# A change to a kernel

A Trainium2 kernel in raw Bass. Each change is traced through the code before it is run; then its result is given, and at the end why.

## The inputs

From the reference program:

~~~python
kernel_name = 'mk_decoder_preln_d4_seqx_r8_1126f1'
~~~

The reference program's inputs, by name, type and shape:

~~~text
x: float32 [32, 128, 128]
ctx_1024: float32 [32, 128, 128]
L0_attn_Wq: float32 [128, 128]
L0_attn_Wk: float32 [128, 128]
L0_attn_Wv: float32 [128, 128]
L0_attn_Wo: float32 [128, 128]
L0_attn_bo: float32 [128]
L0_attn_Aq: float32 [16, 128]
L0_attn_Bq: float32 [128, 16]
L0_attn_Ak: float32 [16, 128]
L0_attn_Bk: float32 [128, 16]
L0_attn_Av: float32 [16, 128]
L0_attn_Bv: float32 [128, 16]
L0_attn_Ao: float32 [16, 128]
L0_attn_Bo: float32 [128, 16]
L0_xattn_wq: float32 [128, 128]
L0_xattn_bq: float32 [128]
L0_xattn_wk: float32 [128, 128]
L0_xattn_bk: float32 [128]
L0_xattn_wv: float32 [128, 128]
L0_xattn_bv: float32 [128]
L0_xattn_wo: float32 [128, 128]
L0_xattn_bo: float32 [128]
L0_ffn_phi_w: float32 [2048, 128]
L0_ffn_phi_b: float32 [2048]
L0_ffn_expert_w: float32 [64, 128, 128]
L0_ffn_expert_b: float32 [64, 128]
L1_attn_Wq: float32 [128, 128]
L1_attn_Wk: float32 [128, 128]
L1_attn_Wv: float32 [128, 128]
L1_attn_conv_q: float32 [128, 4]
L1_attn_conv_k: float32 [128, 4]
L1_attn_conv_v: float32 [128, 4]
L1_attn_W_init: float32 [1, 16, 8, 8]
L1_attn_ln_gamma: float32 [8]
L1_attn_ln_beta: float32 [8]
L1_attn_Wg: float32 [128, 128]
L1_attn_Wo: float32 [128, 128]
L1_xattn_Wq: float32 [128, 1024]
L1_xattn_bq: float32 [1024]
L1_xattn_Wk: float32 [128, 1024]
L1_xattn_bk: float32 [1024]
L1_xattn_Wv: float32 [128, 1024]
L1_xattn_bv: float32 [1024]
L1_xattn_Wf: float32 [1024, 128]
L1_xattn_bf: float32 [128]
L1_ffn_weight: float32 [128, 128]
L1_ffn_bias: float32 [128]
L2_attn_w_qkv: float32 [384, 128]
L2_attn_w_out: float32 [128, 128]
L2_xattn_Wq: float32 [128, 128]
L2_xattn_bq: float32 [128]
L2_xattn_Wk: float32 [128, 128]
L2_xattn_bk: float32 [128]
L2_xattn_Wv: float32 [128, 128]
L2_xattn_bv: float32 [128]
L2_xattn_Wo: float32 [128, 128]
L2_xattn_bo: float32 [128]
L2_ffn_router_w: float32 [32, 128]
L2_ffn_router_bias: float32 [32]
L2_ffn_gate_w: float32 [32, 128, 128]
L2_ffn_up_w: float32 [32, 128, 128]
L2_ffn_down_w: float32 [32, 128, 128]
L2_ffn_sgate_w: float32 [512, 128]
L2_ffn_sup_w: float32 [512, 128]
L2_ffn_sdown_w: float32 [128, 512]
L3_attn_w_q: float32 [16, 64, 128]
L3_attn_w_k: float32 [16, 64, 128]
L3_attn_w_v: float32 [16, 64, 128]
L3_attn_w_o: float32 [128, 1024]
L3_xattn_Wi_w: float32 [8, 384]
L3_xattn_Wi_b: float32 [8]
L3_xattn_Wf_w: float32 [8, 384]
L3_xattn_Wf_b: float32 [8]
L3_xattn_gn_w: float32 [128]
L3_xattn_gn_b: float32 [128]
L3_ffn_ln1_w: float32 [128]
L3_ffn_ln1_b: float32 [128]
L3_ffn_ln2_w: float32 [128]
L3_ffn_ln2_b: float32 [128]
L3_ffn_w_qkv: float32 [128, 384]
L3_ffn_b_qkv: float32 [384]
L3_ffn_w_o: float32 [128, 128]
L3_ffn_b_o: float32 [128]
L3_ffn_w_gate: float32 [128, 8]
L3_ffn_w1: float32 [8, 128, 512]
L3_ffn_b1: float32 [8, 512]
L3_ffn_w2: float32 [8, 512, 128]
L3_ffn_b2: float32 [8, 128]
~~~

## The kernel

This version passes the check below. Parts that the changes do not touch are left out, as marked.

~~~python
from contextlib import ExitStack
import numpy as np
import concourse.bass as bass
from concourse import mybir
F32 = mybir.dt.float32
I32 = mybir.dt.int32
ALU = mybir.AluOpType
ACT = mybir.ActivationFunctionType
AXX = mybir.AxisListType.X
P = 128
NB = 32
DM = 128
# ... lines 13 to 25 left out
def wait(eng, sem, value):
    if isinstance(value, int) and value <= 0:
        return
    eng.wait_ge(sem, value)
# ... lines 30 to 50 left out
class Sems:
    def __init__(self, nc, ctx, n):
        self.nc = nc
        self.pool = [ctx.enter_context(nc.semaphore(f"stage_sem_{i}")) for i in range(n)]
# ... lines 55 to 89 left out
class Consts:
# ... lines 91 to 94 left out
    def __init__(self, nc, ctx):
        self.tile = ctx.enter_context(nc.sbuf_tensor("const_tile", [P, sum(self.PARTS.values())], F32))
# ... lines 97 to 181 left out
def head_attention(nc, C, sems, tag, *, src, dest, wq, wk, wv, wo, out_bias, ctx_dram=None, q_bias=None, k_bias=None,
                   affine=None, sink=None, beside=None):
    with ExitStack() as x:
# ... lines 185 to 205 left out
        with nc.Block() as block:
            @block.sync
            def _(sp):
                if beside is not None:
                    beside(sp)
                for b in range(0 if ctx_dram is None else NB):
# ... lines 212 to 214 left out
            def _(pool):
# ... lines 216 to 236 left out
                def step(b):
# ... lines 238 to 245 left out
                    if sink is not None and span(b - 2):
# ... lines 247 to 250 left out
            def _(pe):
# ... lines 252 to 266 left out
                def project(b):
# ... lines 268 to 270 left out
                    if ctx_dram is not None:
                        wait(pe, ctx_in[b % 4], 16 * (b // 4 + 1))
                    kv = xnT[:, b % 2, :] if ctx_dram is None else ctxT[:, b % 4, :]
# ... lines 274 to 372 left out
            def _(act):
# ... lines 374 to 382 left out
                def copy_qk(b):
# ... lines 384 to 386 left out
                    if q_bias is None:
# ... lines 388 to 392 left out
                def copy_normed(b):
                    wait(act, qkv_mm, b - 1)
                    wait(act, xnt_mm, b + 1)
                    if affine is None:
# ... lines 397 to 488 left out
    C.l0x_dram = {n: nc.dram_tensor(f"l0x_dram_{n}", (P, NB, DM) if n[1] == "p" else (NB, P, DM), F32,
                                    kind="Internal").ap() for n in ("qn", "vn", "on", "vp")}
# ... lines 491 to 534 left out
        on = sb("on", [P, 8, DM])
# ... lines 536 to 950 left out
def combine_slots(nc, C, sems, tag, X, XT, phiX, val):
    TOK, CH, RING = 256, 16, 3
# ... lines 953 to 1115 left out
def stage_l0_ffn(nc, C, sems, d, X):
    with ExitStack() as x:
# ... lines 1118 to 1121 left out
        with ExitStack() as y:
            sy = lambda n, shape: y.enter_context(nc.sbuf_tensor(f"l0f_{n}", shape, F32))
# ... lines 1124 to 1696 left out
def wide_head_attention(nc, C, sems, tag, X, wq, wk, wv, wf, scale, out_bias=None, ctx_dram=None,
                        q_bias=None, k_bias=None):
    with ExitStack() as x:
# ... lines 1700 to 1721 left out
        kv = xnT if ctx_dram is None else ctxT
        with nc.Block() as block:
            @block.sync
            def _(sp):
# ... lines 1726 to 1728 left out
                if ctx_dram is not None:
                    each(sp, load_ctx)
            @block.gpsimd
            def _(pool):
# ... lines 1733 to 1739 left out
                def step(b, s, tail, head, front):
# ... lines 1741 to 1746 left out
                    if front and ahead(b) and out_bias is not None:
# ... lines 1748 to 1753 left out
                if out_bias is not None:
# ... lines 1755 to 1758 left out
            def _(pe):
# ... lines 1760 to 1772 left out
                def project_k(b, s, n):
                    if ctx_dram is not None:
# ... lines 1775 to 1844 left out
            def _(dve):
# ... lines 1846 to 1851 left out
                def copy_keys(b, s, n):
                    wait(dve, s_mm, count(b, 2, -2))
                    wait(dve, k_mm, count(b, 2, n + 1))
                    if k_bias is None:
# ... lines 1856 to 1874 left out
                def add(b):
                    wait(dve, y_mm, count(b, 1, 1))
                    if out_bias is not None:
                        wait(dve, biased, count(b, 1, 1))
                    nc.vector.tensor_tensor(tile_of(X, b), tile_of(X, b), TO[:, 0:P], ALU.add).then_inc(x_done, 1)
                def step(b, s, tail, head, front):
# ... lines 1881 to 1889 left out
                    if front and q_bias is not None:
# ... lines 1891 to 1910 left out
                if q_bias is not None:
# ... lines 1912 to 1917 left out
            def _(act):
# ... lines 1919 to 1945 left out
                def step(b, s, tail, head, front):
# ... lines 1947 to 1951 left out
                    if front and q_bias is None:
# ... lines 1953 to 1957 left out
                    if front and q_bias is None:
# ... lines 1959 to 1977 left out
                if q_bias is None:
# ... lines 1979 to 2065 left out
    def wait(self):
        self.eng.wait_ge(self.done, self.steps)
# ... lines 2068 to 2117 left out
def turn_all(nc, C, sems, tag, src, dst, affine=None):
    with ExitStack() as x:
        T = [x.enter_context(nc.psum_tensor(f"{tag}_T{i}", [P, 512], F32)) for i in range(2)]
        t_mm, t_done = sems(2)
        with nc.Block() as block:
# ... lines 2123 to 2130 left out
            def _(act):
                for g in range(NB // 4):
                    act.wait_ge(t_mm, g + 1)
                    if affine is None:
# ... lines 2135 to 2160 left out
def quantise(nc, dve, chain, v, m, r, t):
    n = v.shape[1]
    blocks = lambda a: a.rearrange("p (c k) -> p c k", k=32)
# ... lines 2164 to 2167 left out
    step(nc.vector.tensor_reduce, m, blocks(v), AXX, ALU.max, True)
    step(nc.vector.tensor_scalar, m, m, 1 / 7.5, 1e-30, ALU.mult, ALU.max)
    step(nc.vector.reciprocal, r, m)
    step(nc.vector.tensor_tensor, blocks(y), blocks(v), bcast_in(r, 32), ALU.mult)
# ... lines 2172 to 2184 left out
    step(nc.vector.tensor_tensor, blocks(v), blocks(v), bcast_in(m, 32), ALU.mult)
def stage_l1_ffn(nc, C, sems, d, X):
    with ExitStack() as x:
# ... lines 2188 to 2193 left out
        CH = 8 * DM
# ... lines 2195 to 2226 left out
def route(nc, C, sems, tag, XT, wr, bias, share, experts, k, sel):
    n = NB * experts
    with ExitStack() as x:
# ... lines 2230 to 2238 left out
        with nc.Block() as block:
# ... lines 2240 to 2245 left out
            def _(dve):
# ... lines 2247 to 2251 left out
                for i in range(banks):
                    b0, b1 = i * per, min(NB, (i + 1) * per)
                    logits = L[i][:, 0:(b1 - b0) * experts].rearrange("p (b e) -> p b e", e=experts)
                    if bias is None:
# ... lines 2256 to 2277 left out
                b_ = cum2 if a is cum else cum
# ... lines 2279 to 2292 left out
def experts_sum(nc, C, sems, tag, X, XT, share, n_experts, chunks, w1, wu, w2, b1=None, beside=None):
    units = n_experts * chunks
    GROUPS = NB // 4
    with ExitStack() as x:
# ... lines 2297 to 2302 left out
        with nc.Block() as block:
            @block.tensor
            def _(pe):
                def up(i, n):
# ... lines 2307 to 2309 left out
                    if wu is not None:
# ... lines 2311 to 2329 left out
            def _(act):
                if wu is None:
                    act.sem_inc(h_done, 2)
                def hidden(i, n):
                    act.wait_ge(u_mm, i * units + (n + 1))
                    if wu is None:
# ... lines 2336 to 2345 left out
            def _(pool):
                pool.sem_inc(down_mm, 2)
                pool.sem_inc(x_done, 2)
                if beside is not None:
                    beside(pool)
            @block.vector
            def _(dve):
                if wu is not None:
# ... lines 2354 to 2368 left out
                for i in range(GROUPS):
                    for n in range(units):
                        if wu is not None:
# ... lines 2372 to 2377 left out
ROW = P + 2
I32 = mybir.dt.int32
def assign_rows(nc, C, sems, tag, XN, sel, share, experts, k, XS, idx, owner):
    n = NB * experts
    with ExitStack() as x:
        sb = lambda nm, shape: x.enter_context(nc.sbuf_tensor(f"{tag}_{nm}", shape, F32))
        pos, cum, cum2 = [sb(nm, [P, NB, experts]) for nm in ("pos", "cum", "cum2")]
        blocks, run, run2 = [sb(nm, [P, 1, experts]) for nm in ("blocks", "run", "run2")]
# ... lines 2386 to 2398 left out
        with nc.Block() as block:
            @block.vector
            def _(dve):
# ... lines 2402 to 2412 left out
                step(nc.vector.tensor_reduce, blocks[:, 0, :], larger[:, :, :], AXX, ALU.add)
                ends = running(nc, chain, blocks, run, run2, ALU.add)[:, 0, :]
                step(nc.vector.tensor_tensor, first[:, :], ends, blocks[:, 0, :], ALU.subtract)
# ... lines 2416 to 2426 left out
                chosen = cum2 if nth is cum else cum
                for i in range(k):
# ... lines 2429 to 2433 left out
                    step(nc.vector.tensor_reduce, XS[:, :, i, P + 1], chosen[:, :, :], AXX, ALU.add)
                step(nc.vector.tensor_copy, idx[:, :, :], rows[:, :, :])
                step(nc.vector.scalar_tensor_tensor, XS[:, :, :, P].bitcast(I32), bcast_in(C.steps, k), float(k),
# ... lines 2437 to 2453 left out
            def _(act):
                for b in range(NB):
                    nc.scalar.copy(XS[:, b, :, 0:P], bcast_mid(tile_of(XN, b), k)).then_inc(copied, 1)
        sems.clear()
def expert_blocks(nc, C, sems, tag, Xs, Ys, weights, owner, k, blocks, chunks, gated, out, affine=None):
    width = weights.shape[2]
    with ExitStack() as x:
# ... lines 2461 to 2473 left out
        with nc.Block() as block:
            @block.sync
            def _(sp):
                def rows(g):
                    for s in range(4):
                        wait(sp, out[s], 16 * (g - 5))
                    sp.dma_start(xb[:, 4 * (g % 6):4 * (g % 6) + 4, :],
                                 Xs[512 * g:512 * g + 512].rearrange("(j p) c -> p j c", p=P)).then_inc(x_in[g % 6], 16)
# ... lines 2482 to 2488 left out
                for j in range(1, blocks):
                    weights_of(j)
                    if j % 4 == 0 and j // 4 + 1 < blocks // 4:
                        rows(j // 4 + 1)
            @block.tensor
            def _(pe):
# ... lines 2495 to 2512 left out
                for j in range(-2, blocks):
                    if j + 2 < blocks:
                        turn(j + 2)
                    if 0 <= j + 1 < blocks:
# ... lines 2517 to 2520 left out
            def _(act):
                def copy_turned(j):
                    wait(act, xt_mm, j + 1)
                    wait(act, u_mm, j - 1)
                    if affine is None:
                        nc.scalar.copy(xT[:, j % 2, :], T[j % 2][:, 0:P]).then_inc(xt_done, 1)
                    else:
                        nc.scalar.activation(xT[:, j % 2, :], T[j % 2][:, 0:P], ACT.Identity, bias=affine[1],
                                             scale=affine[0]).then_inc(xt_done, 1)
                def gate(j):
                    wait(act, u_mm, j + 1)
                    if gated:
                        wait(act, h_done, j - 1)
                        nc.scalar.activation(sg[:, j % 2, :], G[j % 2][:, 0:P], ACT.Silu).then_inc(silu_done, 1)
                    else:
                        wait(act, y_mm, j - 1)
                        for c in range(chunks):
                            ins = nc.scalar.activation(h[:, j % 2, c * P:(c + 1) * P], G[j % 2][:, c * P:(c + 1) * P],
                                                       ACT.Gelu_apprx_tanh,
                                                       bias=W[:, j % 8, 2 * chunks * P + c:2 * chunks * P + c + 1])
                        ins.then_inc(h_done, 1)
                for j in range(-2, blocks):
                    if j + 2 < blocks:
                        copy_turned(j + 2)
                    if 0 <= j + 1 < blocks:
                        gate(j + 1)
            @block.vector
            def _(dve):
                def product(j):
                    wait(dve, silu_done, j + 1)
                    wait(dve, y_mm, j - 1)
                    nc.vector.tensor_tensor(h[:, j % 2, :], sg[:, j % 2, :], G[j % 2][:, P:2 * P], ALU.mult).then_inc(h_done, 1)
                def weigh(j):
                    wait(dve, y_mm, j + 1)
                    wait(dve, out[j % 4], 16 * (j // 4))
                    nc.vector.tensor_scalar(ys[:, j % 4, :], Y[j % 2][:, 0:P], slot(j)[:, P + 1:P + 2], None,
                                            ALU.mult).then_inc(y_done, 1)
                for j in range(-1, blocks):
                    if gated and j + 1 < blocks:
                        product(j + 1)
                    if j >= 0:
                        weigh(j)
            @block.gpsimd
            def _(pool):
                for j in range(blocks):
                    wait(pool, y_done, j + 1)
                    pool.indirect_dma_start(Ys[:, :], bass.IndirectOffsetOnAxis(slot(j)[:, P:P + 1].bitcast(I32), 0), ys[:, j % 4, :], None,
                                            bounds_check=NB * P * k - 1, oob_is_err=False).then_inc(out[j % 4], 16)
                for s in range(4):
                    pool.wait_ge(out[s], 16 * (blocks // 4))
        sems.clear()
def add_rows(nc, C, sems, tag, Ys, X, k):
    GROUPS = NB // 4
    with ExitStack() as x:
        y = x.enter_context(nc.sbuf_tensor(f"{tag}_y", [P, 8, k, P], F32))
        y0, y1, summed, x_done = sems(4)
        y_in = [y0, y1]
        with nc.Block() as block:
            @block.sync
            def _(sp):
                for g in range(GROUPS):
                    wait(sp, x_done, g - 1)
                    src = Ys[512 * k * g:512 * k * (g + 1)].rearrange("(b p i) c -> p b (i c)", p=P, i=k)
                    sp.dma_start(y[:, 4 * (g % 2):4 * (g % 2) + 4, :, :].rearrange("p b i c -> p b (i c)"),
                                 src).then_inc(y_in[g % 2], 16)
            @block.vector
            def _(dve):
                done = 0
                for g in range(GROUPS):
                    dve.wait_ge(y_in[g % 2], 16 * (g // 2 + 1))
                    part = y[:, 4 * (g % 2):4 * (g % 2) + 4, :, :]
                    left = k
                    while left > 1:
                        half = left // 2
                        nc.vector.tensor_tensor(part[:, :, 0:half, :], part[:, :, 0:half, :], part[:, :, half:left, :],
                                                ALU.add).then_inc(summed, 1)
                        done, left = done + 1, half
                        dve.wait_ge(summed, done)
                    dst = X[:, g * 512:(g + 1) * 512].rearrange("p (b c) -> p b c", b=4)
                    nc.vector.tensor_tensor(dst, dst, part[:, :, 0, :], ALU.add).then_inc(x_done, 1)
        sems.clear()
def rows_in_dram(nc, tag, k, blocks):
    return [nc.dram_tensor(f"{tag}_{n}", shape, F32, kind="Internal").ap()
            for n, shape in (("sorted", (blocks * P, ROW)), ("results", (NB * P * k, P)))]
def clear_rows(pool, blank, k, cleared):
# ... lines 2606 to 2614 stand in the diff
def stage_l2_ffn(nc, C, sems, d, X):
    E, SHARED, K = 32, 4, 4
    BLOCKS = NB * K + E
    Xs, Ys = rows_in_dram(nc, "l2f", K, BLOCKS)
    with ExitStack() as x:
        sb = lambda n, shape: x.enter_context(nc.sbuf_tensor(f"l2f_{n}", shape, F32))
        owner = x.enter_context(nc.sbuf_tensor("l2f_owner", [1, 2 * P], I32))
        scattered, blank_in = C.l2f_scattered, C.blank_in
        with ExitStack() as y:
            sy = lambda n, shape: y.enter_context(nc.sbuf_tensor(f"l2f_{n}", shape, F32))
            XS = sy("XS", [P, NB, K, ROW])
            XT = sy("XT", [P, NB * DM])
            share, sel = [sy(n, [P, NB, E]) for n in ("share", "sel")]
            all_one = sy("all_one", [P, NB, SHARED])
            wr = sy("wr", [P, E])
            rb = sy("rb", [P, E])
            blank = sy("blank", [P, ROW])
            idx = y.enter_context(nc.sbuf_tensor("l2f_idx", [P, K, NB], I32))
            wg, wu, wd = [sy(n, [P, SHARED, DM]) for n in ("wg", "wu", "wd")]
            w_in, ones_done, cleared = sems(3)
            with nc.Block() as block:
                @block.sync
                def _(sp):
                    sp.dma_start(wr[:, :], d["l2f_wr"]).then_inc(w_in, 16)
                    sp.dma_start(rb[:, :], row_bcast(d["l2f_rb"], E)).then_inc(w_in, 16)
                    for w, n in ((wg, "l2f_wg"), (wu, "l2f_wu"), (wd, "l2f_wd")):
                        sp.dma_start(w[:, :, :], d[n]).then_inc(w_in, 16)
                    sp.wait_ge(cleared, 2)
                    sp.dma_start(Xs.rearrange("(j p) c -> p j c", p=P), bcast_mid(blank[:, :], BLOCKS)).then_inc(blank_in, 16)
                    sp.wait_ge(w_in, 5 * 16)
                @block.gpsimd
                def _(pool):
                    clear_rows(pool, blank, K, cleared)
                    pool.memset(all_one[:, :, :], 1.0).then_inc(ones_done, 1)
            sems.clear()
            with nc.sbuf_tensor("l2f_XN", [P, NB * DM], F32) as XN:
                normalise_all(nc, C, sems, "l2f_n", X, XN)
                turn_all(nc, C, sems, "l2f_t", XN, XT)
                route(nc, C, sems, "l2f_r", XT, wr[:, :], rb[:, :], share[:, :, :], E, K, sel[:, :, :])
# ... lines 2654 to 2660 stand in the diff
def stage_l3_ffn(nc, C, sems, d, X):
    E, CH, K = 8, 4, 2
    BLOCKS = NB * K + E
    Xs, Ys = rows_in_dram(nc, "l3f", K, BLOCKS)
    with ExitStack() as x:
        sb = lambda n, shape: x.enter_context(nc.sbuf_tensor(f"l3f_{n}", shape, F32))
        H = sb("H", [P, NB * DM])
        v = sb("v", [P, 7])
        bo = sb("bo", [P, DM])
        bv = sb("bv", [P, P])
        wg = sb("wg", [P, E])
        b2 = sb("b2", [E, DM])
        blank = sb("blank", [P, ROW])
        owner = x.enter_context(nc.sbuf_tensor("l3f_owner", [1, 2 * P], I32))
        normalise_all(nc, C, sems, "l3f_u", X, H)
        with ExitStack() as y:
            w = y.enter_context(nc.sbuf_tensor("l3f_w", [P, 4, DM], F32))
            w_in, wide_done, b_mm, b_done, cleared = sems(5)
            with nc.psum_tensor("l3f_pb", [P, 512], F32) as pb, nc.Block() as block:
                @block.sync
                def _(sp):
                    sp.dma_start(w[:, :, :], d["l3f_w"]).then_inc(w_in, 16)
                    sp.dma_start(v[:, :], d["l3f_v"]).then_inc(w_in, 16)
                    sp.dma_start(bo[:, :], d["l3f_bo"].to_broadcast([P, DM])).then_inc(w_in, 16)
                    for t, n in ((wg[:, :], "wg"), (b2[:, :], "b2")):
                        sp.dma_start(t, d["l3f_" + n]).then_inc(C.experts_in, 16)
                    sp.wait_ge(cleared, 2)
                    sp.dma_start(Xs.rearrange("(j p) c -> p j c", p=P), bcast_mid(blank[:, :], BLOCKS)).then_inc(C.experts_in, 16)
                @block.gpsimd
                def _(pool):
                    clear_rows(pool, blank, K, cleared)
                @block.tensor
                def _(pe):
                    pe.wait_ge(wide_done, 1)
                    nc.tensor.matmul(pb[:, 0:DM], bv[:, :], w[:, 3, :], start=True, stop=True).then_inc(b_mm, 1)
                @block.vector
                def _(dve):
                    dve.wait_ge(w_in, 48)
                    nc.vector.tensor_copy(bv[:, :], v[:, 6:7].to_broadcast([P, P])).then_inc(wide_done, 1)
                    dve.wait_ge(b_mm, 1)
                    nc.vector.tensor_tensor(bo[:, :], bo[:, :], pb[:, 0:DM], ALU.add).then_inc(b_done, 1)
            sems.clear()
            head_attention(nc, C, sems, "l3f", src=H, dest=H, wq=w[:, 0, :], wk=w[:, 1, :], wv=w[:, 2, :],
                           wo=w[:, 3, :], out_bias=bo[:, :], q_bias=v[:, 4:5], k_bias=v[:, 5:6],
                           affine=(v[:, 0:1], v[:, 1:2]), sink=X)
        with ExitStack() as y:
            sy = lambda n, shape: y.enter_context(nc.sbuf_tensor(f"l3f_{n}", shape, F32))
            XS = sy("XS", [P, NB, K, ROW])
            XT = sy("XT", [P, NB * DM])
            share, sel = [sy(n, [P, NB, E]) for n in ("share", "sel")]
            idx = y.enter_context(nc.sbuf_tensor("l3f_idx", [P, K, NB], I32))
            with nc.Block() as block:
                @block.sync
                def _(sp):
                    sp.wait_ge(C.experts_in, 3 * 16)
            normalise_all(nc, C, sems, "l3f_n", H, H)
            turn_all(nc, C, sems, "l3f_t", H, XT, affine=(v[:, 2:3], v[:, 3:4]))
            route(nc, C, sems, "l3f_r", XT, wg[:, :], None, share[:, :, :], E, K, sel[:, :, :])
            assign_rows(nc, C, sems, "l3f_a", H, sel[:, :, :], share[:, :, :], E, K, XS, idx, owner)
            t_mm, t_done, y_mm, x_done = sems(4)
            T, Y = [[y.enter_context(nc.psum_tensor(f"l3f_{n}{i}", [P, 512], F32)) for i in range(2)] for n in "TY"]
            sT = sy("sT", [E, NB, P])
            with nc.Block() as block:
                @block.gpsimd
                def _(pool):
                    scatter_tokens(pool, XS, idx, Xs, K, BLOCKS, C.l3f_scattered)
                @block.tensor
                def _(pe):
                    for g in range(NB // 4):
                        wait(pe, t_done, g - 1)
                        for k in range(4):
                            mm = nc.tensor.transpose(T[g % 2][0:E, k * P:(k + 1) * P], share[:, 4 * g + k, :], C.ident)
                        mm.then_inc(t_mm, 1)
                    for g in range(NB // 4):
                        wait(pe, x_done, g - 1)
                        pe.wait_ge(t_done, g + 1)
                        for k in range(4):
                            mm = nc.tensor.matmul(Y[g % 2][:, k * P:(k + 1) * P], sT[:, 4 * g + k, :], b2[:, :],
                                                  start=True, stop=True)
                        mm.then_inc(y_mm, 1)
# ... lines 2741 to 2753 left out
        expert_blocks(nc, C, sems, "l3f_b", Xs, Ys, d["l3f_we"], owner, K, BLOCKS, CH, False, C.l3f_out,
                      affine=(v[:, 2:3], v[:, 3:4]))
        add_rows(nc, C, sems, "l3f_o", Ys, X, K)
def stage_l3_xattn(nc, C, sems, d, X):
# ... lines 2758 to 2761 left out
    with ExitStack() as x:
# ... lines 2763 to 2770 left out
        with nc.sbuf_tensor("l3x_XN", [P, NB * DM], F32) as XN:
            normalise_all(nc, C, sems, "l3x_n", X, XN)
            turn_all(nc, C, sems, "l3x_t", XN, XT)
        with ExitStack() as y:
            sy = lambda n, shape: y.enter_context(nc.sbuf_tensor(f"l3x1_{n}", shape, F32))
# ... lines 2776 to 2782 left out
            with nc.Block() as block:
# ... lines 2784 to 2831 left out
                def _(dve):
# ... lines 2833 to 2845 left out
                    M = running(nc, chain, it, u, w if F is v else v, ALU.max)
                    assert M is u
# ... lines 2848 to 2854 left out
        with ExitStack() as y:
            sy = lambda n, shape: y.enter_context(nc.sbuf_tensor(f"l3x2_{n}", shape, F32))
# ... lines 2857 to 2870 left out
            with nc.Block() as block:
                @block.sync
                def _(sp):
                    def load(b, s):
# ... lines 2875 to 2883 left out
                        sp.dma_start(vn[:, s, :], dram_of(d["ctx"], b)).then_inc(v_in[s], 16)
# ... lines 2885 to 2972 left out
                            weights = H[:, at, :, HD].rearrange("p a h -> p (a h)")
                        heads = lambda n: O[s][:, n * P:(n + 1) * P].rearrange("p (h k) -> p h k", k=HD)
                        nc.scalar.copy(values, heads(0))
                        nc.scalar.copy(weights, heads(1)[:, :, 0]).then_inc(o_done, 1)
                    def step(b, s, tail, head, front):
                        if tail:
                            copy_sums(shift(b, -1), 1 - s)
                        if front:
                            exps(shift(b, 1), 1 - s)
                        if tail:
                            copy_out(shift(b, -1), 1 - s)
                    exps(0, 0)
                    pipeline(act, step)
            sems.clear()
        n = sb("n", [P, ROWS])
        o = sb("o", [P, ROWS, HD])
        o2 = sb("o2", [P, ROWS, HD])
        mean = sb("mean", [P, ROWS])
        var = sb("var", [P, ROWS])
        rstd = sb("rstd", [P, ROWS])
        PARTS = 4
        per = ROWS // PARTS
        dev = sb("dev", [P, ROWS])
        steps, var_done, dev_done, rstd_done, scaled, out_done = sems(6)
        sums = H[:, :, :, :].rearrange("p b h k -> p (b h) k")
        with nc.Block() as block:
            @block.vector
            def _(dve):
                chain = Chain(dve, steps)
                def step(f, *args):
                    chain.wait()
                    chain.add(f(*args))
                chain.add(nc.vector.scalar_tensor_tensor(n[:, :], sums[:, :, HD], -1.0, sums[:, :, HD], ALU.mult, ALU.max))
                step(nc.vector.tensor_tensor, n[:, :], n[:, :], em[:, :, :].rearrange("p b h -> p (b h)"), ALU.max)
                step(nc.vector.tensor_scalar, n[:, :], n[:, :], 1e-6, 1.0, ALU.add, ALU.mult)
                step(nc.vector.reciprocal, n[:, :], n[:, :])
                def add(q):
                    dve.wait_ge(out_done, q + 1)
                    part = X[:, q * per * HD:(q + 1) * per * HD]
                    nc.vector.tensor_tensor(part, part, o[:, q * per:(q + 1) * per, :].rearrange("p c k -> p (c k)"),
                                            ALU.add)
                for q in range(PARTS):
                    r = slice(q * per, (q + 1) * per)
                    step(nc.vector.tensor_tensor, o[:, r, :], sums[:, r, 0:HD], bcast_in(n[:, r], HD), ALU.mult)
                    step(nc.vector.tensor_reduce, mean[:, r], o[:, r, :], AXX, ALU.add)
                    step(nc.vector.tensor_scalar, mean[:, r], mean[:, r], 1.0 / HD, 0.0, ALU.mult, ALU.add)
                    step(nc.vector.tensor_tensor, o[:, r, :], o[:, r, :], bcast_in(mean[:, r], HD), ALU.subtract)
                    step(nc.vector.tensor_tensor, o2[:, r, :], o[:, r, :], o[:, r, :], ALU.mult)
                    chain.wait()
                    nc.vector.tensor_reduce(var[:, r], o2[:, r, :], AXX, ALU.add).then_inc(var_done, 1)
                    dve.wait_ge(dev_done, q + 1)
                    nc.vector.reciprocal(rstd[:, r], dev[:, r]).then_inc(rstd_done, 1)
                    if q > 0:
                        add(q - 1)
                add(PARTS - 1)
            @block.scalar
            def _(act):
                for q in range(PARTS):
                    r = slice(q * per, (q + 1) * per)
                    act.wait_ge(var_done, q + 1)
                    nc.scalar.activation(dev[:, r], var[:, r], ACT.Sqrt, bias=C.eps, scale=1.0 / HD).then_inc(dev_done, 1)
            @block.gpsimd
            def _(pool):
                for q in range(PARTS):
                    r = slice(q * per, (q + 1) * per)
                    pool.wait_ge(rstd_done, q + 1)
                    pool.tensor_tensor(o[:, r, :], o[:, r, :], bcast_in(rstd[:, r], HD), ALU.mult).then_inc(scaled, 1)
                    part = o[:, r, :].rearrange("p (b h) k -> p b (h k)", h=HEADS)
                    pool.wait_ge(scaled, 2 * q + 1)
                    pool.tensor_tensor(part, part, bcast_mid(gn[:, 0, :], per // HEADS), ALU.mult).then_inc(scaled, 1)
                    pool.wait_ge(scaled, 2 * q + 2)
                    pool.tensor_tensor(part, part, bcast_mid(gn[:, 1, :], per // HEADS), ALU.add).then_inc(out_done, 1)
        sems.clear()
STAGES = [stage_l0_values, stage_l0_attn, stage_l0_xattn, stage_l0_ffn, stage_l1_attn, stage_l1_xattn, stage_l1_ffn, stage_l2_attn,
          stage_l2_xattn, stage_l2_ffn, stage_l3_attn, stage_l3_xattn, stage_l3_ffn]
def build(nc, d, x_dram, out_dram, stages=None):
    with ExitStack() as ctx:
        X = ctx.enter_context(nc.sbuf_tensor("x_sbuf", [P, NB * DM], F32))
        C = Consts(nc, ctx)
        C.x_in = ctx.enter_context(nc.semaphore("x_in"))
        x_out = ctx.enter_context(nc.semaphore("x_out"))
        C.v_moved = ctx.enter_context(nc.semaphore("l0x_v_moved"))
        C.experts_in = ctx.enter_context(nc.semaphore("experts_in"))
        C.l2f_scattered = ctx.enter_context(nc.semaphore("l2f_scattered"))
        C.l3f_scattered = ctx.enter_context(nc.semaphore("l3f_scattered"))
        C.l3f_out = [ctx.enter_context(nc.semaphore(f"l3f_out{i}")) for i in range(4)]
        C.l2f_out = [ctx.enter_context(nc.semaphore(f"l2f_out{i}")) for i in range(4)]
        C.blank_in = ctx.enter_context(nc.semaphore("l2f_blank_in"))
        sems = Sems(nc, ctx, 44)
        stages = STAGES if stages is None else stages
        if stages[0] is not stage_l0_values:
            with nc.Block() as block:
                @block.sync
                def _(sp):
                    sp.dma_start(C.tile[:, :], d["consts"]).then_inc(C.x_in, 16)
                    sp.dma_start(X[:, :], x_dram).then_inc(C.x_in, 16)
                    sp.wait_ge(C.x_in, 32)
        for stage in stages:
            stage(nc, C, sems, d, X)
        with nc.Block() as block:
            @block.sync
            def _(sp):
                sp.dma_start(out_dram, X[:, :]).then_inc(x_out, 16)
                sp.wait_ge(x_out, 16)
def arrange(v):
    t = lambda a: np.ascontiguousarray(np.swapaxes(a, -1, -2))
    cols = lambda arrays: np.ascontiguousarray(np.stack(arrays, axis=1))
    a = {"consts": Consts.values()}
    a["l0a_w"] = cols([t(v["L0_attn_W" + n]) for n in "qkvo"])
    a["l0a_a"] = cols([v["L0_attn_A" + n] for n in "qkvo"])
    a["l0a_b"] = cols([t(v["L0_attn_B" + n]) for n in "qkvo"])
    a["l0a_bo"] = v["L0_attn_bo"][None]
    a["ctxT"] = t(v["ctx_1024"])
    a["ctxT_rows"] = v["ctx_1024"].transpose(2, 0, 1).reshape(P, NB * P)
    a["l0x_w"] = cols([t(v["L0_xattn_w" + n]) for n in "qkvo"])
    a["l0f_phiT"] = t(v["L0_ffn_phi_w"])
    a["l0f_phi_b"] = v["L0_ffn_phi_b"]
    a["l0f_ew"] = v["L0_ffn_expert_w"].transpose(1, 0, 2)
    a["l0f_eb"] = v["L0_ffn_expert_b"]
    a["l1a_w"] = cols([t(v["L1_attn_W" + n]) for n in "qkvgo"])
    a["l1a_conv"] = np.concatenate([v["L1_attn_conv_" + n] for n in "qkv"]).T.reshape(-1)
    blocks = np.zeros((16, 8, 16, 8), np.float32)
    blocks[np.arange(16), :, np.arange(16), :] = v["L1_attn_W_init"][0]
    a["l1a_w0"] = blocks.reshape(P, P)
    a["l1a_gb"] = cols([np.tile(v["L1_attn_ln_" + n], 16) for n in ("gamma", "beta")])
    a["l2a_w"] = np.concatenate([v["L2_attn_w_qkv"].T, v["L2_attn_w_out"].T], axis=1)
    chunks = lambda m: m.reshape(8, P, -1).transpose(1, 0, 2)
    a["l1x_w"] = cols([v["L1_xattn_W" + n] for n in "qkv"])
    a["l1x_wf"] = chunks(v["L1_xattn_Wf"])
    a["l1x_b"] = cols([v["L1_xattn_b" + n].reshape(8, P).T for n in "qkv"])
    a["l1x_bf"] = v["L1_xattn_bf"][None]
    a["l3a_w"] = cols([v["L3_attn_w_" + n].reshape(8 * P, P).T for n in "qkv"])
    a["l3a_wf"] = chunks(v["L3_attn_w_o"].T)
    a["l2x_w"] = cols([t(v["L2_xattn_W" + n]) for n in "qkvo"])
    a["l2x_b"] = cols([v["L2_xattn_b" + n] for n in "qkv"])
    a["l2x_bo"] = v["L2_xattn_bo"][None]
    a["l1f_w"], a["l1f_b"] = v["L1_ffn_weight"], v["L1_ffn_bias"]
    a["l2f_wr"], a["l2f_rb"] = v["L2_ffn_router_w"].T, v["L2_ffn_router_bias"]
    shared = lambda w: v[w].reshape(4, P, P)
    for n, name in (("wg", "sgate_w"), ("wu", "sup_w")):
        a["l2f_" + n] = shared("L2_ffn_" + name).transpose(2, 0, 1)
    a["l2f_wd"] = v["L2_ffn_sdown_w"].reshape(P, 4, P).transpose(2, 1, 0)
    a["l2f_w"] = np.concatenate([t(v["L2_ffn_" + n]) for n in ("gate_w", "up_w", "down_w")], axis=2)
    a["l3f_w"] = cols([*np.split(v["L3_ffn_w_qkv"], 3, axis=1), v["L3_ffn_w_o"]])
    a["l3f_v"] = cols([v["L3_ffn_ln" + n] for n in ("1_w", "1_b", "2_w", "2_b")] + np.split(v["L3_ffn_b_qkv"], 3))
    a["l3f_bo"] = v["L3_ffn_b_o"][None]
    a["l3f_wg"], a["l3f_b2"] = v["L3_ffn_w_gate"], v["L3_ffn_b2"]
    w1 = v["L3_ffn_w1"]
    w2 = v["L3_ffn_w2"].reshape(8, 4, P, P).transpose(0, 2, 1, 3).reshape(8, P, 4 * P)
    a["l3f_we"] = np.concatenate([w1, w2, t(v["L3_ffn_b1"].reshape(8, 4, P))], axis=2)
    gates = np.concatenate([v["L3_xattn_Wi_w"], v["L3_xattn_Wf_w"]]).reshape(16, 3, P)
    a["l3x_wg"] = gates.transpose(2, 1, 0)
    a["l3x_gb"] = np.concatenate([v["L3_xattn_Wi_b"], v["L3_xattn_Wf_b"]])[:, None]
    a["l3x_gnw"], a["l3x_gnb"] = v["L3_xattn_gn_w"], v["L3_xattn_gn_b"]
    a["ctx"] = v["ctx_1024"]
    a["l0x_b"] = cols([v["L0_xattn_b" + n][None] for n in "qkvo"])
    return a
def kernel(**inputs):
    import concourse.bacc as bacc
    from concourse.bass_utils import run_bass_kernel_spmd
    v = {n: np.asarray(a) for n, a in inputs.items()}
    arrays = {n: np.ascontiguousarray(a) for n, a in arrange(v).items()}
    arrays["x_tokens"] = np.ascontiguousarray(v["x"].transpose(1, 0, 2).reshape(P, NB * DM))
    nc = bacc.Bacc("TRN2", target_bir_lowering=False, num_devices=1)
    d = {n: nc.dram_tensor("in_" + n, a.shape, F32, kind="ExternalInput").ap() for n, a in arrays.items()}
    out = nc.dram_tensor("out", (P, NB * DM), F32, kind="ExternalOutput").ap()
    build(nc, d, d["x_tokens"], out)
    r = run_bass_kernel_spmd(nc, [{"in_" + n: a for n, a in arrays.items()}], core_ids=[0])
    return np.ascontiguousarray(r.results[0]["out"].reshape(P, NB, DM).transpose(1, 0, 2))
~~~

## The check

Each version is built for the chip and then run in the instruction-level simulator with its race detector on. The run must end, and the outputs must be finite and agree with the reference within bounds. A version can fail by a data race, a semaphore race, a deadlock, NaN or inf, wrong values, a read of memory that it has not written, or a refusal by the build. The simulator fills memory that was never written with NaN and refuses most reads of bytes that still belong to an earlier tile.

## Change 1, to the kernel above

~~~diff
--- before.py
+++ after.py
@@ -2606,9 +2606,11 @@
     pool.memset(blank[:, :], 0.0).then_inc(cleared, 1)
     pool.wait_ge(cleared, 1)
     pool.memset(blank[:, P:P + 1].bitcast(I32), NB * P * k).then_inc(cleared, 1)
-def scatter_tokens(pool, XS, idx, Xs, k, blocks, scattered):
+def scatter_tokens(pool, XS, idx, Xs, k, blocks, scattered, flying=None):
     for b in range(NB):
         for i in range(k):
+            if flying is not None:
+                wait(pool, scattered, 16 * (b * k + i - flying + 1))
             pool.indirect_dma_start(Xs[:, :], bass.IndirectOffsetOnAxis(idx[:, i, b:b + 1], 0), XS[:, b, i, :], None,
                                     bounds_check=blocks * P - 1, oob_is_err=False).then_inc(scattered, 16)
     pool.wait_ge(scattered, 16 * NB * k)
@@ -2654,7 +2656,7 @@
                 assign_rows(nc, C, sems, "l2f_a", XN, sel[:, :, :], share[:, :, :], E, K, XS, idx, owner)
             def beside(pool):
                 pool.wait_ge(blank_in, 16)
-                scatter_tokens(pool, XS, idx, Xs, K, BLOCKS, scattered)
+                scatter_tokens(pool, XS, idx, Xs, K, BLOCKS, scattered, flying=2)
             experts_sum(nc, C, sems, "l2f_e", X, XT, all_one, SHARED, 1, wg, wu, wd, beside=beside)
         expert_blocks(nc, C, sems, "l2f_b", Xs, Ys, d["l2f_w"], owner, K, BLOCKS, 1, True, C.l2f_out)
         add_rows(nc, C, sems, "l2f_o", Ys, X, K)
~~~

### Trace

1. Hunk one: `scatter_tokens` gains `flying=None`. Before each `indirect_dma_start` it may issue `wait(pool, scattered, 16 * (b * k + i - flying + 1))`. It touches semaphore `scattered`, source `XS`, offsets `idx` and DRAM `Xs`. Hunk two: the `beside` of `stage_l2_ffn` passes `flying=2`, so `scattered` is `C.l2f_scattered` and `k` is 4. No shape, bank, buffer or tag changes.

2. Other caller: `stage_l3_ffn` calls `scatter_tokens(pool, XS, idx, Xs, K, BLOCKS, C.l3f_scattered)` without the argument. `flying is not None` is false there, so its instruction stream stays as it was.

3. Values of the new wait: write n = 4b + i, so the threshold is 16(n - 1).
   - n = 0 gives -16 and n = 1 gives 0. Both return early through `if isinstance(value, int) and value <= 0`.
   - n = 2 gives 16, n = 3 gives 32, and n = 64 (b = 16, i = 0) gives 1008.
   - The last trip, n = 127, gives 2016.
   - The closing wait stays `16 * NB * k` = 2048.

4. Can a threshold be out of reach? Before DMA n, DMAs 0 to n-1 have been issued, worth 16n increments. The wait asks for 16(n - 1), at most 2016 of 2032 on the last trip. These DMAs need nothing later from the pool queue. The pool block runs `pool.sem_inc(down_mm, 2)` and `pool.sem_inc(x_done, 2)` before `beside(pool)`, so those credits are not held behind the new waits. The deadlock question closes.

5. Does the semaphore begin at zero and have one user? `C.l2f_scattered` comes from `ctx.enter_context(nc.semaphore("l2f_scattered"))`, outside the reused pool of 44. In the printed lines it is passed only to this call. The stage appears once in `STAGES`. The old final wait of 2048 matches 128 DMAs times 16, so no second source of increments shows up.

6. Which increments meet the first live wait? At n = 2 the queue holds DMA 0 (b=0, i=0) and DMA 1 (b=0, i=1), both ending in `.then_inc(scattered, 16)`. No wait stands between them, as n = 1 skipped. The threshold is 16 and up to 32 can arrive. Are the 16 necessarily those of DMA 0? The Trainium skill's DMA page says a DMA's 16 is made of separate +1 writes from engines that finish independently. It also says two DMAs in flight sharing one semaphore can fill each other's count. Eight from DMA 0 and eight from DMA 1 therefore satisfy 16 with neither complete. That wait can be met by different increments.

7. Could pool queue order close it? Both DMAs are issued by the pool, but the same skill page says DMAs through one engine or queue are not ordered in completion, and that only the full increment proves landing. The queue does not fix which increments arrive first.

8. Does it recur? At n = 64, the previous wait proved only that the sum was at least 992 with 63 DMAs issued. One more is then issued and the threshold 1008 stands against a possible 1024. One DMA's worth of increments is always spare, so every live wait from n = 2 to n = 127 is ambiguous. Only the closing 2048 equals everything issued.

9. Comparison with other shared-count waits: `w_in` is awaited at `5 * 16` after five loads, `C.experts_in` at `3 * 16` after three, and `C.x_in` at 32 after two. Each equals the total issued. Some streams with partial progress are split instead: `y_in[g % 2]`, `x_in[g % 6]`, `out[j % 4]`. For `out`, DVE waits `16 * (j // 4)` before filling the same slot and pool issues after `y_done`, so only one DMA per semaphore is open. The new wait has no such split.

10. Does the ambiguity damage data? `XS` and `idx` are not rewritten during the loop, rows of `Xs` are cleared before `pool.wait_ge(blank_in, 16)`, and the final wait of 2048 still covers every scatter. No buffer reuse rests on the partial waits. Operands of the DMA are unchanged. Data race, wrong values and NaN close.

11. Weighing: numbers should remain right and the loop should end, but the wait for 16 before the third scatter, with two DMAs open on one semaphore, is a semaphore ambiguity present on every schedule. The forecast is that the race detector reports a semaphore race there. The remaining doubt is whether it treats same-queue pool DMAs as ordered.

Verdict before the run: it fails with a semaphore race (chance of passing: 10 in 100).

### Result

The version failed with a semaphore race.

~~~text
SemaphoreRace: Pool (I-32073) waits for semaphore $104 l2f_scattered >= 16, which can be met by Pool (I-32067) (incremented it to 16) and also by Pool (I-32070) (incremented it to 32): on hardware the wait may pass after either.
~~~

## Trying a fix

Step 6 found this fault: I-32067 and I-32070 are likely scatters 0 and 1, whose increments take `l2f_scattered` to 16 and 32 before the wait for 16. A repair needs one semaphore per flying slot, the split step 9 notes for `out[j % 4]`.

~~~diff
--- before.py
+++ after.py
@@ -2610,9 +2610,15 @@
     for b in range(NB):
         for i in range(k):
+            n = b * k + i
+            landed = scattered if flying is None else scattered[n % flying]
             if flying is not None:
-                wait(pool, scattered, 16 * (b * k + i - flying + 1))
+                wait(pool, landed, 16 * (n // flying))
             pool.indirect_dma_start(Xs[:, :], bass.IndirectOffsetOnAxis(idx[:, i, b:b + 1], 0), XS[:, b, i, :], None,
-                                    bounds_check=blocks * P - 1, oob_is_err=False).then_inc(scattered, 16)
-    pool.wait_ge(scattered, 16 * NB * k)
+                                    bounds_check=blocks * P - 1, oob_is_err=False).then_inc(landed, 16)
+    if flying is None:
+        pool.wait_ge(scattered, 16 * NB * k)
+    else:
+        for s in range(flying):
+            pool.wait_ge(scattered[s], 16 * (NB * k // flying))
 def stage_l2_ffn(nc, C, sems, d, X):
     E, SHARED, K = 32, 4, 4
@@ -3056,5 +3062,5 @@
         C.v_moved = ctx.enter_context(nc.semaphore("l0x_v_moved"))
         C.experts_in = ctx.enter_context(nc.semaphore("experts_in"))
-        C.l2f_scattered = ctx.enter_context(nc.semaphore("l2f_scattered"))
+        C.l2f_scattered = [ctx.enter_context(nc.semaphore(f"l2f_scattered{i}")) for i in range(2)]
         C.l3f_scattered = ctx.enter_context(nc.semaphore("l3f_scattered"))
         C.l3f_out = [ctx.enter_context(nc.semaphore(f"l3f_out{i}")) for i in range(4)]
~~~

Before scatter n, its semaphore has received only n // 2 scatters, and the wait asks for all 16 * (n // 2) of their increments; the next one is issued after the wait. Two scatters can still fly. The closing waits ask for 1024 on each semaphore, 64 scatters apiece. One semaphore is added, which should fit. The small risk is a left-out use of `C.l2f_scattered` as a single semaphore. Chance of passing: 94 in 100.

The patched version passed the check.

The run confirms that a semaphore for each slot clears the report (the patched version was not run on a chip). The patch cures the fault and keeps the cap of two. It gives up one freedom: scatter n must await scatter n - 2, even if n - 1 landed first. The try's "A repair needs one semaphore per flying slot" is too strong: by the same rule, a wait before every second scatter for everything issued by then would also keep the cap of two on one semaphore, but no pair could then overlap the next (not run). The extra semaphore fitted, and the feared left-out use of `C.l2f_scattered` did not show. `16 * (NB * k // flying)` covers every scatter only where `flying` divides `NB * k`, as 2 does.

## Why change 1 failed

The rule is the one that the Trainium skill's DMA page gives: a DMA's 16 is made of separate increments, so with two DMAs in flight on one semaphore a wait on that semaphore proves that either has landed only if it counts all the increments of both. Before the change these lines issued the same scatters unwaited and asked only for the total, 2048.

On a chip the partial wait could pass with both scatters unfinished, so the cap of two would be loose. The printed code reuses nothing on its strength, and the 2048 wait still covers all scatters, so results should be unharmed (not run).

The trace in hindsight. The forecast was right, and step 6 decided it. Recounted: the thresholds 1008 at n = 64 and 2016 at n = 127, the 2032 available at n = 127, and the total 2048 all hold. The result settles the doubt left in step 11: being issued from the same Pool queue did not exempt the pair. Step 5 is confined to printed lines for the semaphore's users; the patched version turned `C.l2f_scattered` into a list and still passed. Step 10's claim of no data damage also rests on the left-out `assign_rows` lines that form `idx`; the failing result does not test it.

To carry over. When a wait that limits DMAs in flight is added on one shared semaphore, compare its threshold with everything that can have arrived by then. An increment that the wait does not count is safe if it is ordered after the wait, or after the increments that the wait does count; if it is ordered after neither, the wait does not prove that the intended DMA has landed. Either keep at most one DMA open per semaphore at such a wait, or make the wait count all the open ones whose increments are ordered after neither.
